# Gated linear attention with a top-two mixture of eight experts

A Trainium2 kernel in raw Bass, and a series of changes to it. Each change is traced through the code, then its result is given.

The kernel normalises 8,192 token rows in sixteen units of 512, computes router logits, keys and key norms, and turns the logits into a table of expert slots. The experts then run over 512-slot blocks whose bounds come from `starts` and `ends`, with rows gathered from `xn_dram` into `slot_rows`; a last phase runs the attention recurrence and adds the weighted expert rows. The SBUF tiles of the three phases, `early`, `mid` and `late`, reuse the same bytes, and PSUM is one tensor of eight banks. Each of the five engines runs its own program, and explicit semaphores such as `turned`, `ss_done`, `table_done`, `routed` and `len_ready` order all sharing between them.

## The inputs

The reference program's inputs, by name, type and shape:

~~~text
L0_attn_x: float32 [32, 256, 128]
L0_attn_Wq: float32 [128, 128]
L0_attn_Wk: float32 [128, 128]
L0_attn_Wv: float32 [128, 128]
L0_attn_Wf: float32 [16, 128]
L0_attn_Wg1: float32 [8, 128]
L0_attn_Wg2: float32 [128, 8]
L0_attn_ln_w: float32 [128]
L0_attn_Wo: float32 [128, 128]
L0_ffn_Wg: float32 [128, 8]
L0_ffn_bg: float32 [8]
L0_ffn_W0: float32 [8, 128, 512]
L0_ffn_b0: float32 [8, 512]
L0_ffn_W1: float32 [8, 128, 512]
L0_ffn_b1: float32 [8, 512]
L0_ffn_W2: float32 [8, 512, 128]
L0_ffn_b2: float32 [8, 128]
~~~

## The kernel

This version passes the check below. Parts that the changes do not touch are left out, as marked.

~~~python
from contextlib import ExitStack
import numpy as np
import concourse.bass as bass
from concourse import mybir
F32 = mybir.dt.float32
F32R = mybir.dt.float32r
BF16 = mybir.dt.bfloat16
I32 = mybir.dt.int32
U32 = mybir.dt.uint32
ALU = mybir.AluOpType
ACT = mybir.ActivationFunctionType
AX = mybir.AxisListType
P = 128
D = 128
H = 16
HD = D // H
SEQ = 256
T = 32 * SEQ
TILES = T // P
UNIT = 512
UNITS = T // UNIT
UT = UNIT // P
E = 8
HID = 512
HC = HID // P
BLOCK = 512
HALF = BLOCK // 2
SUBS = HALF // P
MAX_BLOCKS = 2 * T // BLOCK + E - 1
MIN_BLOCKS = 2 * T // BLOCK
TABLE = (MAX_BLOCKS + 1) * BLOCK // P
EPS = 1e-5
NORM_MIN_SQ = 1e-24
POOL_CONSTS = 6 + HD
POOL_V = (0, 2, 4, 6)
DVE_V = tuple(v for v in range(HD) if v not in POOL_V)
Q, K, V, F, L, G = range(6)
def build(nc, x, w_proj, wg1, wg2t, wot, ln_w, gate_b, w0, w1, w2, b0, b1, b2,
          ident_in, below_in, heads_in, spread_in, collect_in, center_in, iota_in, token_in, rank_in, out):
    xn_dram = nc.dram_tensor("xn_dram", [T, D], F32, kind="Internal").ap()
    y_dram = nc.dram_tensor("y_dram", [MAX_BLOCKS * BLOCK, D], F32, kind="Internal").ap()
    x_units = x.rearrange("(u j p) d -> u p j d", p=P, j=UT)
    xn_units = xn_dram.rearrange("(u j p) d -> u p j d", p=P, j=UT)
    out_units = out.rearrange("(u j p) d -> u p j d", p=P, j=UT)
    y_halves = y_dram.rearrange("(n s p) d -> n p s d", p=P, s=SUBS)
    with ExitStack() as ctx:
        def sb(name, shape, dt=F32, to=ctx):
            return to.enter_context(nc.sbuf_tensor(name, shape, dt))
        def sem(name):
            return ctx.enter_context(nc.semaphore(name))
        psum = ctx.enter_context(nc.psum_tensor("psum", [P, 8, 512], F32))
# ... lines 52 to 62 left out
        wo_c = sb("wo_c", [P, D])
        collect = sb("collect", [P, HD, P])
        spread = sb("spread", [P, HD, P], F32R)
        weight1 = sb("weight1", [P, TILES])
        weight2 = sb("weight2", [P, TILES])
        slots_u = sb("slots_u", [P, 2, TILES], U32)
        token_of = sb("token_of", [P, TABLE], U32)
        tokens_now = sb("tokens_now", [P, 2, SUBS], U32)
        slots_now = sb("slots_now", [P, 2, 2, UT], U32)
        starts = sb("starts", [P, E], I32)
        ends = sb("ends", [P, E], I32)
        k_len = sb("k_len", [P, TILES * H])
        eps_col = sb("eps_col", [P, 1])
        early = ExitStack()
        x_rows = sb("x_rows", [P, 4, UT, D], to=early)
        xn_rows = sb("xn_rows", [P, 4, UT, D], to=early)
        spread_raw = sb("spread_raw", [P, HD, P], to=early)
        proj_raw = sb("proj_raw", [P, 5, D], to=early)
        wg1_s = sb("wg1_s", [HD, D], to=early)
        wg2t_s = sb("wg2t_s", [HD, D], to=early)
        wot_s = sb("wot_s", [P, D], to=early)
        wo_l = sb("wo_l", [P, D], to=early)
        lnw_s = sb("lnw_s", [P, 1], to=early)
        center = sb("center", [P, P], to=early)
        heads = sb("heads", [P, H], to=early)
        logits_t = sb("logits_t", [E, 2, UNIT], to=early)
        zeros = sb("zeros", [P, BLOCK // P, D], to=early)
        bn = sb("bn", [P, 4, UT, 6], to=early)
        mean_var = sb("mean_var", [P, 4, UT, 2], to=early)
        std = sb("std", [P, 4, UT], to=early)
        rstd = sb("rstd", [P, 4, UT], to=early)
        k_sq = sb("k_sq", [P, 2, UNIT], to=early)
        ss = sb("ss", [P, TILES * H], to=early)
        bias_g = sb("bias_g", [P, UT, E], to=early)
        rank_c = sb("rank_c", [P, E, TILES], to=early)
        logits = sb("logits", [P, E, TILES], to=early)
        logits2 = sb("logits2", [P, E, TILES], to=early)
        eq1 = sb("eq1", [P, E, TILES], to=early)
        eq2 = sb("eq2", [P, E, TILES], to=early)
        cand1 = sb("cand1", [P, E, TILES], to=early)
# ... lines 103 to 131 left out
        tile_f = sb("tile_f", [P, 2, TILES], to=early)
        iota = sb("iota", [P, TABLE], to=early)
        token_c = sb("token_c", [P, TILES], to=early)
        below_raw = sb("below_raw", [P, P], to=early)
        below = sb("below", [P, P], BF16, to=early)
        ones_b = sb("ones_b", [P, P], BF16, to=early)
        zero_r = sb("zero_r", [P, TABLE], F32R, to=early)
        is_row = sb("is_row", [P, 4, P], F32R, to=early)
        is_tile = sb("is_tile", [P, 4, TABLE], F32R, to=early)
        early.close()
        mid = ExitStack()
        w_raw = sb("w_raw", [P, 2, 2, HID], to=mid)
        w2_s = sb("w2_s", [P, 2, HC, D], to=mid)
        slot_rows = sb("slot_rows", [P, 2, SUBS, D], to=mid)
        b0_s = sb("b0_s", [P, E * HC], to=mid)
        b1_s = sb("b1_s", [P, E * HC], to=mid)
        b2_s = sb("b2_s", [P, E * D], to=mid)
        xs_hi = sb("xs_hi", [P, 2, HALF], F32R, to=mid)
        xs_lo = sb("xs_lo", [P, 2, HALF], F32R, to=mid)
        w_hi = sb("w_hi", [P, 2, 2, HID], F32R, to=mid)
        w_lo = sb("w_lo", [P, 2, 2, HID], F32R, to=mid)
        gated = sb("gated", [P, HC, HALF], to=mid)
        hidden = sb("hidden", [P, 2, HC, HALF], to=mid)
        y_rows = sb("y_rows", [P, 2, SUBS, D], to=mid)
        mid.close()
        late = ExitStack()
        q_s = sb("q_s", [P, 2, UNIT], to=late)
        v_s = sb("v_s", [P, 2, UNIT], to=late)
        v_hi = sb("v_hi", [P, 2, UNIT], F32R, to=late)
        v_lo = sb("v_lo", [P, 2, UNIT], F32R, to=late)
        decay_t = sb("decay_t", [P, UNIT], to=late)
        decay = sb("decay", [P, 2, UNIT], to=late)
        gate_t = sb("gate_t", [P, 2, UNIT], to=late)
# ... lines 165 to 178 left out
        out_s = sb("out_s", [P, 2, UT, D], to=late)
        inv_u = sb("inv_u", [P, 2, UT * H, HD], to=late)
        late.close()
        consts_in = sem("consts_in")
        stood = sem("stood")
        early_consts = sem("early_consts")
        proj_in = sem("proj_in")
        pool_consts = sem("pool_consts")
        x_in = [sem(f"x_in{m}") for m in range(4)]
        bn_ready = sem("bn_ready")
# ... lines 189 to 192 left out
        xn_out = [sem(f"xn_out{m}") for m in range(4)]
        turned = sem("turned")
        hi_ready = sem("hi_ready")
        lo_ready = sem("lo_ready")
# ... lines 197 to 203 left out
        fold_ps = sem("fold_ps")
        fold = sem("fold")
        g_hi_ready = sem("g_hi_ready")
        folded = sem("folded")
        k_done = sem("k_done")
        k_ready = sem("k_ready")
        sq_ready = sem("sq_ready")
        ss_done = sem("ss_done")
        ss_ready = sem("ss_ready")
        len_ready = sem("len_ready")
        route = sem("route")
        gap_ready = sem("gap_ready")
# ... lines 216 to 270 left out
        FIRST_LOADS = [(ident, ident_in), (proj_raw, w_proj)]
        EARLY_LOADS = [(wg1_s, wg1), (wg2t_s, wg2t),
# ... lines 273 to 275 left out
        def wait(eng, semaphore, value):
            if not (isinstance(value, int) and value <= 0):
                eng.wait_ge(semaphore, value)
        def stand_apart(eng):
            eng.sem_inc(stood, 1)
        def units_in_pairs(eng, body):
            for u in range(4):
                body(u, u % 2, u // 2)
            with eng.Fori(2, UNITS // 2) as i:
                body(2 * i, 0, i)
                body(2 * i + 1, 1, i)
        def pipeline(eng, body):
            for u in range(4):
                body(u, u, 0)
            with eng.Fori(1, UNITS // 4) as i:
                for m in range(4):
                    body(4 * i + m, m, i)
            for u in range(UNITS, UNITS + 4):
                body(u, u % 4, u // 4)
        def back(u, m, k, n):
            return u - n, (m - n) % 4, k + (m - n) // 4
        def exists(u):
            return not isinstance(u, int) or 0 <= u < UNITS
        def units_in_steps(eng, step):
            for u in range(3):
                step(u, u % 2, u // 2, u == 0, False)
            with eng.Fori(1, UNITS // 2 - 1) as i:
                step(2 * i + 1, 1, i, False, False)
                step(2 * i + 2, 0, i + 1, False, False)
            step(UNITS - 1, 1, UNITS // 2 - 1, False, True)
        def block_range(eng, e):
            start = eng.value_load(starts[0:1, bass.ds(e, 1)], min_val=0, max_val=MAX_BLOCKS)
            end = eng.value_load(ends[0:1, bass.ds(e, 1)], min_val=1, max_val=MAX_BLOCKS)
            return start, end
        def all_blocks(eng):
            return eng.value_load(ends[0:1, E - 1:E], min_val=1, max_val=MAX_BLOCKS)
        def one(view, i):
            if isinstance(i, int):
                return view[i]
            if len(view.shape) == 4:
                return view[bass.ds(i, 1)].rearrange("u p j d -> (u p) j d")
            return view[bass.ds(i, 1)].rearrange("u p d -> (u p) d")
        block = ctx.enter_context(nc.Block())
        @block.sync
        def _(sp):
            def load_x(u, m):
                sp.dma_start(x_rows[:, m], one(x_units, u)).then_inc(x_in[m], 16)
            load_x(0, 0)
            for dst, src in FIRST_LOADS:
# ... lines 325 to 333 left out
            def store_rows(u, m):
                sp.wait_ge(xn_ready, u + 1)
                sp.dma_start(one(xn_units, u), xn_rows[:, m]).then_inc(xn_out[m], 16)
            with sp.Fori(0, UNITS // 4 - 1) as i:
                for m in range(4):
                    store_rows(4 * i + m, m)
                    load_x(4 * i + m + 4, m)
            for m in range(4):
                store_rows(UNITS - 4 + m, m)
            for m in range(4):
                sp.wait_ge(xn_out[m], 16 * (UNITS // 4))
            sp.wait_ge(zeros_out, 16 * (MAX_BLOCKS - MIN_BLOCKS))
            sp.sem_inc(rows_stored, 1)
            def load_raw(e, par):
                sp.dma_start(w_raw[:, par, 0], one(w0, e)).then_inc(raw_in[par], 16)
                sp.dma_start(w_raw[:, par, 1], one(w1, e)).then_inc(raw_in[par], 16)
            def load_w2(e, par):
                sp.dma_start(w2_s[:, par], one(w2, e)).then_inc(w2_in[par], 16)
            sp.wait_ge(turned, UNITS)
            sp.wait_ge(fold, 3)
            sp.wait_ge(folded, 2)
            sp.wait_ge(pool_consts, POOL_CONSTS)
            load_raw(0, 0)
            load_w2(0, 0)
            for dst, src in ((b0_s, b0), (b1_s, b1), (b2_s, b2)):
                sp.dma_start(dst[:], src).then_inc(bias_in, 16)
            load_raw(1, 1)
            sp.wait_ge(routed, 1)
            for h in range(2):
                sp.sem_inc(y_out[h], 16)
            with sp.Fori(0, E // 2) as pair:
                for ep in range(2):
                    e = 2 * pair + ep
                    start, end = block_range(sp, e)
                    sp.wait_ge(down_done, 2 * start + 2)
                    load_w2((e + 1) % E, 1 - ep)
                    sp.wait_ge(w_split, e + 1)
                    load_raw((e + 2) % E, ep)
                    with sp.Fori(start, end) as b:
                        for h in range(2):
                            sp.wait_ge(y_ready, 2 * b + h + 3)
# ... lines 375 to 384 left out
            def load_res(u, par):
                wait(sp, attn_x_ready, UT * (u - 1))
                sp.dma_start(x_res[:, par], one(x_units, u)).then_inc(res_in[par], 16)
            def store(u, par):
                sp.wait_ge(sum_ready, u + 1)
                sp.dma_start(one(out_units, u), out_s[:, par]).then_inc(out_out[par], 16)
            load_res(0, 0)
            load_res(1, 1)
            with sp.Fori(0, UNITS // 2 - 1) as i:
                for par in range(2):
                    store(2 * i + par, par)
                    load_res(2 * i + par + 2, par)
            store(UNITS - 2, 0)
            store(UNITS - 1, 1)
            for par in range(2):
                sp.wait_ge(out_out[par], 16 * (UNITS // 2))
        @block.gpsimd
        def _(pool):
            pool.memset(zeros[:], 0.0).then_inc(zeros_ready, 1)
            pool.memset(ones_b[:], 1.0).then_inc(pool_consts, 1)
            pool.memset(ones_e[:], 1.0).then_inc(pool_consts, 1)
            pool.memset(not_first[:, :, 1:TILES], 1.0).then_inc(pool_consts, 1)
            pool.memset(not_first[:, :, 0:1], 0.0).then_inc(pool_consts, 1)
            pool.wait_ge(zeros_ready, 1)
            pool.tensor_copy(zero_r[:], zeros[:].rearrange("p j d -> p (j d)")[:, 0:TABLE]).then_inc(pool_consts, 1)
            pool.wait_ge(consts_in, 16 * len(EARLY_LOADS))
            pool.tensor_copy(below[:], below_raw[:]).then_inc(pool_consts, 1)
            for v in range(HD):
                pool.tensor_copy(spread[:, v], spread_raw[:, v]).then_inc(pool_consts, 1)
            pool.wait_ge(routed, 1)
            pool.wait_ge(turned, UNITS)
            pool.wait_ge(rows_stored, 1)
            total = all_blocks(pool)
            with pool.Fori(0, total + 1) as b:
                for h in range(2):
                    pool.wait_ge(xs_turned, 2 * b + h + 1)
                    at = bass.ds((2 * b + h) * SUBS, SUBS)
                    pool.tensor_copy(tokens_now[:, h], token_of[:, at]).then_inc(tokens_ready, 1)
                    pool.wait_ge(tokens_ready, 2 * b + h + 1)
                    stand_apart(pool)
                    for s in range(SUBS):
                        pool.indirect_dma_start(slot_rows[:, h, s], None, xn_dram,
                                                bass.IndirectOffsetOnAxis(tokens_now[:, h, s:s + 1], 0)
                                                ).then_inc(rows_in[h], 16)
            pool.wait_ge(experts_over, 1)
            def add_rows(u, par):
                pool.wait_ge(y_scaled, 2 * UT * (u + 1))
                wait(pool, sum_ready, u - 1)
                pool.tensor_tensor(y12[:, par], y1[:, par], y2[:, par], ALU.add).then_inc(y12_ready, 1)
            def step(u, par, k, first, last):
# ... lines 435 to 437 left out
                for n, v in enumerate(POOL_V):
                    pool.wait_ge(state_ready, HD * u + v + 1)
                    wait(pool, collected, HD * u + v - 3)
                    pool.tensor_tensor(q_state[:, v % 4], state[:, v % 4], q_s[:, par], ALU.mult
                                       ).then_inc(qs_pool, 1)
                    for choice, rows in ((0, y1), (1, y2)):
                        pool.indirect_dma_start(
                            rows[:, par, n], None, y_dram,
                            bass.IndirectOffsetOnAxis(slots_now[:, par, choice, n:n + 1], 0),
                        ).then_inc(y_in[par], 16)
# ... lines 448 to 450 left out
            units_in_steps(pool, step)
            add_rows(UNITS - 1, 1)
        @block.scalar
        def _(act):
            act.wait_ge(early_consts, 1)
            def std_of(u, m):
                act.wait_ge(stats_ready, u + 1)
                wait(act, rstd_ready, u - 3)
                act.activation(std[:, m], mean_var[:, m, :, 1], ACT.Sqrt, bias=eps_col[:, 0:1]
                               ).then_inc(std_ready, 1)
            def high_part(u, par):
                act.wait_ge(turned, u + 1)
                stand_apart(act)
                act.activation(x_hi[:, bass.ds(UNIT * u, UNIT)], bank[par][:, :], ACT.Copy).then_inc(hi_ready, 1)
            def logits_row(u, par):
                act.wait_ge(logits_t_done, u + 1)
                wait(act, logits_done, u - 1)
                act.activation(logits_t[:, par], bank[2 + par][0:E, :], ACT.Copy).then_inc(logits_t_ready, 1)
            def step_1(u, m, k):
                if exists(u):
                    std_of(u, m)
                if exists(u - 1):
                    high_part(u - 1, (m - 1) % 2)
                if exists(u - 2):
                    logits_row(u - 2, m % 2)
            pipeline(act, step_1)
            def key_unit(u, par, k):
                act.wait_ge(k_done, u + 1)
                stand_apart(act)
                act.activation(keys[:, bass.ds(UNIT * u, UNIT)], bank[2 + par][:, :], ACT.Silu).then_inc(k_ready, 1)
                act.wait_ge(k_ready, u + 1)
                wait(act, ss_done, u - 1)
                stand_apart(act)
                act.activation(k_sq[:, par], keys[:, bass.ds(UNIT * u, UNIT)], ACT.Square).then_inc(sq_ready, 1)
            for u in range(4):
                key_unit(u, u % 2, u // 2)
            act.wait_ge(gap_ready, 1)
            act.activation(e_gap[:], gap[:], ACT.Exp).then_inc(gap_exp, 1)
            with act.Fori(2, UNITS // 2) as i:
                key_unit(2 * i, 0, i)
                key_unit(2 * i + 1, 1, i)
            act.wait_ge(ss_ready, 2)
            act.activation(k_len[:], ss[:], ACT.Sqrt).then_inc(len_ready, 1)
            act.wait_ge(routed, 1)
            act.wait_ge(bias_in, 48)
            def xs_high_part(n, h):
                act.wait_ge(xs_turned, n + 3)
                act.activation(xs_hi[:, h], bank[6 + h][:, 0:HALF], ACT.Copy).then_inc(xs_hi_ready, 1)
            def weights_high_part(s, par, k):
                act.wait_ge(raw_in[par], 32 * (k + 1))
                for i in range(2):
                    act.activation(w_hi[:, par, i], w_raw[:, par, i], ACT.Copy).then_inc(w_hi_ready, 1)
            weights_high_part(0, 0, 0)
            for h in range(2):
                xs_high_part(h, h)
            with act.Fori(0, E // 2) as pair:
                for ep in range(2):
                    e = 2 * pair + ep
                    start, end = block_range(act, e)
                    act.wait_ge(down_done, 2 * start + 2)
                    weights_high_part(e + 1, 1 - ep, pair + ep)
                    with act.Fori(start, end) as b:
                        for h in range(2):
                            for c in range(HC):
# ... lines 515 to 523 left out
            def head(u, par):
                wait(act, o_ready, u - 1)
                stand_apart(act)
                act.activation(inv_u[:, par], inv_norm[:, bass.ds(UT * H * u, UT * H)].unsqueeze(2)
                               .broadcast_to([P, UT * H, HD]), ACT.Copy).then_inc(inv_ready_u, 1)
                act.wait_ge(proj_done, 4 * u + 1)
                act.activation(q_s[:, par], bank[0][:, :], ACT.Silu).then_inc(proj_read, 1)
# ... lines 531 to 553 left out
            def step(u, par, k, first, last):
                if not first:
                    tail(u - 1, 1 - par, k if par else k - 1)
                if not last:
                    head(u + 1, 1 - par)
            units_in_steps(act, step)
            tail(UNITS - 1, 1, UNITS // 2 - 1)
        @block.vector
        def _(dve):
# ... lines 563 to 565 left out
            dve.wait_ge(proj_in, 16 * len(FIRST_LOADS))
            dve.tensor_copy(proj_hi[:, 0:G], proj_raw[:]).then_inc(fold, 1)
            dve.wait_ge(fold, 1)
            dve.tensor_tensor(proj_lo[:, 0:G], proj_raw[:], proj_hi[:, 0:G].bitcast(F32), sub).then_inc(fold, 1)
            def statistics(u, m, k):
                dve.wait_ge(x_in[m], 16 * (k + 1))
                wait(dve, xn_ready, u - 3)
                for j in range(UT):
                    ins = dve.bn_stats(bn[:, m, j], x_rows[:, m, j])
                ins.then_inc(bn_ready, 1)
            def means(u, m):
                dve.wait_ge(bn_ready, u + 1)
                stand_apart(dve)
                for j in range(UT):
                    ins = dve.bn_aggr(mean_var[:, m, j], bn[:, m, j])
                ins.then_inc(stats_ready, 1)
            def inverse_std(u, m):
                dve.wait_ge(std_ready, u + 1)
                dve.reciprocal(rstd[:, m], std[:, m]).then_inc(rstd_ready, 1)
            def norm_rows(u, m, k):
                dve.wait_ge(rstd_ready, u + 1)
                wait(dve, turned, u - 3)
                wait(dve, xn_out[m], 16 * k)
                for j in range(UT):
                    ins = dve.tensor_scalar(xn_rows[:, m, j], x_rows[:, m, j], mean_var[:, m, j, 0:1],
                                            rstd[:, m, j:j + 1], sub, mul)
                ins.then_inc(xn_ready, 1)
            def low_part(u, par):
                at = bass.ds(UNIT * u, UNIT)
                dve.wait_ge(hi_ready, u + 1)
                dve.tensor_tensor(x_lo[:, at], bank[par][:, :], x_hi[:, at].bitcast(F32), sub).then_inc(lo_ready, 1)
            def take_logits(u, par):
                dve.wait_ge(logits_done, u + 1)
                dve.tensor_tensor(logits[:, :, bass.ds(UT * u, UT)].rearrange("p e j -> p j e"),
                                  logits_ps[par].rearrange("p (j e) -> p j e", e=E), bias_g[:], add
                                  ).then_inc(logits_ready, 1)
# ... lines 602 to 616 left out
            def fold_weights():
                dve.wait_ge(consts_in, 16 * len(EARLY_LOADS))
                dve.tensor_scalar(wo_l[:], wot_s[:], lnw_s[:, 0:1], None, mul).then_inc(fold, 1)
                dve.wait_ge(fold_ps, 2)
                dve.tensor_copy(proj_hi[:, G], bank[7][:, 0:D]).then_inc(g_hi_ready, 1)
                dve.wait_ge(g_hi_ready, 1)
                dve.tensor_tensor(proj_lo[:, G], bank[7][:, 0:D], proj_hi[:, G].bitcast(F32), sub).then_inc(folded, 1)
                dve.tensor_copy(wo_c[:], bank[7][:, D:2 * D]).then_inc(folded, 1)
            pipeline(dve, step_1)
            n_route = [0]
            def step_done(ins):
                n_route[0] += 1
                ins.then_inc(route, 1)
                dve.wait_ge(route, n_route[0])
            def over_experts(a):
                return a.unsqueeze(1).broadcast_to([P, E, TILES])
            dve.wait_ge(pool_consts, POOL_CONSTS)
            dve.wait_ge(logits_ready, UNITS + 2)
            source = logits
            for top, eq, cand, first_e, pick in ((top1, eq1, cand1, first1, one1), (top2, eq2, cand2, first2, one2)):
                step_done(dve.tensor_reduce(top[:], source[:].rearrange("p e t -> p t e"), AX.X, ALU.max))
                if source is logits2:
                    step_done(dve.tensor_tensor(gap[:], top2[:], top1[:], sub))
                    dve.sem_inc(gap_ready, 1)
                step_done(dve.tensor_tensor(eq[:], source[:], over_experts(top[:]), ALU.is_equal))
                step_done(dve.tensor_tensor(cand[:], eq[:], rank_c[:], mul))
                step_done(dve.tensor_reduce(first_e[:], cand[:].rearrange("p e t -> p t e"), AX.X, ALU.max))
                step_done(dve.tensor_tensor(pick[:], cand[:], over_experts(first_e[:]), ALU.is_equal))
                if source is logits:
# ... lines 646 to 649 left out
            dve.wait_ge(gap_exp, 1)
            step_done(dve.tensor_scalar(e_sum[:], e_gap[:], 1.0, None, add))
            step_done(dve.reciprocal(weight1[:], e_sum[:]))
            step_done(dve.tensor_tensor(weight2[:], e_gap[:], weight1[:], mul))
# ... lines 654 to 661 left out
            step_done(dve.tensor_reduce(blocks_of[:], over[:], AX.X, add))
            step_done(dve.tensor_scalar(blocks_min[:], blocks_of[:], 1.0, None, ALU.max))
            step_done(dve.tensor_tensor_scan(end_f[:], ones_e[:], blocks_min[:], 0.0, mul, add))
            step_done(dve.tensor_tensor(start_f[:], end_f[:], blocks_min[:], sub))
# ... lines 666 to 668 left out
            step_done(dve.tensor_tensor(place_b[:].rearrange("p e t -> p (e t)"), bank[0][:, :],
                                        place_a[:].rearrange("p e t -> p (e t)"), add))
            step_done(dve.scalar_tensor_tensor(out=place[:], in0=start_f[:].unsqueeze(2).broadcast_to([P, E, TILES]),
                                               scalar=float(BLOCK), in1=place_b[:], op0=mul, op1=add))
            for choice, pick, picked in ((0, one1, picked1), (1, one2, picked2)):
                step_done(dve.tensor_tensor(picked[:], pick[:], place[:], mul))
                step_done(dve.tensor_reduce(slots_f[:, choice], picked[:].rearrange("p e t -> p t e"), AX.X, add))
            step_done(dve.tensor_copy(slots_u[:], slots_f[:]))
            step_done(dve.tensor_scalar(row_u[:], slots_u[:], P - 1, None, ALU.bitwise_and))
            step_done(dve.tensor_scalar(tile_u[:], slots_u[:], 7, None, ALU.logical_shift_right))
            step_done(dve.tensor_copy(row_f[:], row_u[:]))
            step_done(dve.tensor_copy(tile_f[:], tile_u[:]))
            def one_hots(u, par, k):
                for m in range(2 * UT):
                    j, choice, buf = m // 2, m % 2, m % 4
                    t = UT * u + j
                    row, tile = (a[:, choice, bass.ds(t, 1)] for a in (row_f, tile_f))
                    wait(dve, onehot_used, 2 * UT * u + m - 3)
                    dve.tensor_scalar(is_row[:, buf], iota[:, 0:P], row, None, ALU.is_equal).then_inc(onehot_ready, 1)
                    dve.tensor_scalar(is_tile[:, buf], iota[:], tile, token_c[:, bass.ds(t, 1)],
                                      ALU.is_equal, mul).then_inc(onehot_ready, 1)
            units_in_pairs(dve, one_hots)
            dve.wait_ge(ss_done, UNITS)
            for i in range(2):
                dve.tensor_scalar(ss[:, 512 * i:512 * i + 512], bank[5 + i][:, :], NORM_MIN_SQ, None, ALU.max
                                  ).then_inc(ss_ready, 1)
            dve.wait_ge(table_done, 1)
            dve.tensor_scalar(token_of[:], bank[7][:, 0:TABLE], float(T // 2), None, add).then_inc(routed, 1)
            dve.wait_ge(routed, 1)
            dve.wait_ge(len_ready, 1)
            dve.wait_ge(bias_in, 48)
            dve.sem_inc(hidden_ready, HC)
            dve.sem_inc(y_ready, 2)
            def split_weights(s, par):
                for i in range(2):
                    dve.wait_ge(w_hi_ready, 2 * s + i + 1)
                    ins = dve.tensor_tensor(w_lo[:, par, i], w_raw[:, par, i], w_hi[:, par, i].bitcast(F32), sub)
                ins.then_inc(w_split, 1)
            def xs_low_part(n, h):
                dve.wait_ge(xs_hi_ready, n + 1)
                dve.tensor_tensor(xs_lo[:, h], bank[6 + h][:, 0:HALF], xs_hi[:, h].bitcast(F32), sub
                                  ).then_inc(xs_ready, 1)
            split_weights(0, 0)
            for h in range(2):
                xs_low_part(h, h)
            with dve.Fori(0, E // 2) as pair:
                for ep in range(2):
                    e = 2 * pair + ep
# ... lines 717 to 720 left out
                    split_weights(e + 1, 1 - ep)
                    with dve.Fori(start, end) as b:
                        for h in range(2):
                            dve.wait_ge(down_done, 2 * b + h + 1)
# ... lines 725 to 731 left out
                        for h in range(2):
# ... lines 733 to 735 left out
                            dve.wait_ge(y_out[h], 16 * b + 16)
                            for s in range(SUBS):
                                ins = dve.tensor_tensor(y_rows[:, h, s], bank[4 + h][:, D * s:D * s + D],
                                                        b2_s[:, bass.ds(D * e, D)], add)
                            ins.then_inc(y_ready, 1)
            dve.wait_ge(experts_over, 1)
            def head(u, par):
                wait(dve, o_ready, u - 1)
                dve.wait_ge(decay_ready, u + 1)
                for s in range(UNIT // SEQ):
                    dve.memset(decay[:, par, SEQ * s:SEQ * s + 1], 0.0).then_inc(decay_reset, 1)
                dve.wait_ge(v_hi_ready, u + 1)
                dve.tensor_tensor(v_lo[:, par], v_s[:, par], v_hi[:, par].bitcast(F32), sub).then_inc(v_lo_ready, 1)
                dve.wait_ge(inv_turned, u + 1)
                dve.tensor_tensor(k_n[:, par], bank[7][:, :], keys[:, bass.ds(UNIT * u, UNIT)], mul
                                  ).then_inc(kn_ready, 1)
            def statistics_o(u, par):
                dve.wait_ge(o_turned, u + 1)
                wait(dve, std_o_ready, u - 1)
                wait(dve, var_ready, UT * u)
                for j in range(UT):
                    dve.bn_stats(bn_o[:, j], bank[5][:, D * j:D * j + D]).then_inc(bn_o_ready, 1)
                dve.wait_ge(bn_o_ready, UT * (u + 1))
                stand_apart(dve)
                for j in range(UT):
                    dve.bn_aggr(mv_o[:, par, j], bn_o[:, j]).then_inc(var_ready, 1)
# ... lines 762 to 775 left out
            def step(u, par, k, first, last):
# ... lines 777 to 779 left out
                for v in range(HD):
# ... lines 781 to 791 left out
                    if v == HD // 2 and not first:
                        statistics_o(u - 1, 1 - par)
                dve.wait_ge(collected, HD * u + HD)
                dve.scalar_tensor_tensor(out=o_s[:, par], in0=gate_t[:, par], scalar=1.0, in1=bank[4][:, :],
                                         op0=add, op1=mul).then_inc(o_ready, 1)
# ... lines 797 to 801 left out
            units_in_steps(dve, step)
            statistics_o(UNITS - 1, 1)
            sum_up(UNITS - 1, 1, UNITS // 2 - 1)
        @block.tensor
        def _(pe):
            def product3(out_ps, w_h, w_l, x_h, x_l):
                pe.matmul(out_ps, w_h, x_h, start=True, stop=False)
                pe.matmul(out_ps, w_h, x_l, start=False, stop=False)
                return pe.matmul(out_ps, w_l, x_h, start=False, stop=True)
            def fold_weights():
                pe.wait_ge(consts_in, 16 * len(EARLY_LOADS))
                pe.matmul(bank[7][:, 0:D], wg1_s[:], wg2t_s[:], start=True, stop=True).then_inc(fold_ps, 1)
                pe.wait_ge(fold, 3)
                pe.matmul(bank[7][:, D:2 * D], center[:], wo_l[:], start=True, stop=True).then_inc(fold_ps, 1)
            def unit_product(out_ps, which, u):
                at = bass.ds(UNIT * u, UNIT)
                return product3(out_ps, proj_hi[:, which], proj_lo[:, which], x_hi[:, at], x_lo[:, at])
            def logits_columns(u, par):
                pe.wait_ge(lo_ready, u + 1)
                wait(pe, logits_t_ready, u - 1)
                unit_product(bank[2 + par], L, u).then_inc(logits_t_done, 1)
            def logits_back(u, par):
                pe.wait_ge(logits_t_ready, u + 1)
                pe.wait_ge(logits_ready, u + 1)
                stand_apart(pe)
                for j in range(UT):
                    ins = pe.transpose(logits_ps[par][:, E * j:E * j + E], logits_t[:, par, P * j:P * j + P],
                                       ident[0:E, 0:E])
                ins.then_inc(logits_done, 1)
            def turn_rows(u, m):
                pe.wait_ge(xn_ready, u + 1)
                wait(pe, lo_ready, u - 1)
                for j in range(UT):
                    ins = pe.transpose(bank[m % 2][:, P * j:P * j + P], xn_rows[:, m, j], ident[:])
                ins.then_inc(turned, 1)
            def step_1(u, m, k):
                if exists(u - 1):
                    turn_rows(u - 1, (m - 1) % 4)
                if exists(u - 2):
                    logits_columns(u - 2, m % 2)
                if exists(u - 3):
                    logits_back(u - 3, (m - 3) % 2)
                if isinstance(u, int) and u == 3:
                    fold_weights()
            pe.wait_ge(proj_in, 16 * len(FIRST_LOADS))
            pe.wait_ge(fold, 2)
            pipeline(pe, step_1)
            def sums_of_squares(u, par):
                pe.wait_ge(sq_ready, u + 1)
                if isinstance(u, int) and u == 0:
                    pe.wait_ge(logits_ready, UNITS + 2)
                for j in range(UT):
                    ins = pe.matmul(squares_ps[:, bass.ds(H * (UT * u + j), H)], k_sq[:, par, P * j:P * j + P],
                                    heads[:], start=True, stop=True)
                ins.then_inc(ss_done, 1)
            def keys_of(u, par, k):
                wait(pe, k_ready, u - 1)
                unit_product(bank[2 + par], K, u).then_inc(k_done, 1)
                if not (isinstance(u, int) and u == 0):
                    sums_of_squares(u - 1, 1 - par)
            pe.wait_ge(logits_t_ready, UNITS)
            pe.wait_ge(consts_in, 16 * len(EARLY_LOADS))
            for u in range(4):
                keys_of(u, u % 2, u // 2)
            with pe.Fori(2, UNITS // 4) as i:
                keys_of(2 * i, 0, i)
                keys_of(2 * i + 1, 1, i)
            pe.wait_ge(pool_consts, POOL_CONSTS)
            pe.wait_ge(chosen_ready, 1)
            chosen_flat = chosen[:].rearrange("p e t -> p (e t)")
            pe.matmul(bank[0], below[:], chosen_flat, start=True, stop=True)
            pe.matmul(bank[1], ones_b[:], chosen_flat, start=True, stop=True).then_inc(counts_done, 1)
            pe.wait_ge(folded, 2)
            table_ps = bank[7][:, 0:TABLE]
            pe.matmul(table_ps, zero_r[:, 0:P], zero_r[:], start=True, stop=False)
            def table_unit(u):
                for m in range(2 * UT):
                    pe.wait_ge(onehot_ready, 2 * (2 * UT * u + m + 1))
                    pe.matmul(table_ps, is_row[:, m % 4], is_tile[:, m % 4], start=False, stop=False
                              ).then_inc(onehot_used, 1)
            with pe.Fori(0, UNITS // 4) as i:
                for par in range(2):
                    table_unit(4 * i + 2 * par)
                    keys_of(UNITS // 2 + 2 * i + par, par, None)
                    table_unit(4 * i + 2 * par + 1)
            sums_of_squares(UNITS - 1, 1)
            pe.matmul(table_ps, zero_r[:, 0:P], zero_r[:], start=False, stop=True).then_inc(table_done, 1)
            pe.wait_ge(routed, 1)
            pe.wait_ge(len_ready, 1)
            pe.sem_inc(xs_turned, 2)
            pe.sem_inc(down_done, 2)
            def turn_slots(b, h):
                pe.wait_ge(rows_in[h], 32 * b + 32)
                for s in range(SUBS):
                    ins = pe.transpose(bank[6 + h][:, P * s:P * s + P], slot_rows[:, h, s], ident[:])
                ins.then_inc(xs_turned, 1)
            def up(b, h, ep):
                pe.wait_ge(xs_ready, 2 * b + h + 1)
                for c in range(HC):
                    n = (2 * b + h) * HC + c
                    pe.wait_ge(hidden_ready, n + 1)
                    for which, out_ps in ((1, g_ps[c]), (0, h_ps[c])):
                        cols = slice(P * c, P * c + P)
                        ins = product3(out_ps, w_hi[:, ep, which, cols], w_lo[:, ep, which, cols],
                                       xs_hi[:, h], xs_lo[:, h])
                    ins.then_inc(up_done, 1)
            def down(b, h, ep):
                n = 2 * b + h
                pe.wait_ge(hidden_ready, HC * n + 2 * HC)
                pe.wait_ge(y_ready, n + 1)
                for s in range(SUBS):
                    for c in range(HC):
                        ins = pe.matmul(bank[4 + h][:, D * s:D * s + D], hidden[:, h, c, P * s:P * s + P],
                                        w2_s[:, ep, c], start=(c == 0), stop=(c == HC - 1))
                ins.then_inc(down_done, 1)
            for h in range(2):
                turn_slots(0, h)
            with pe.Fori(0, E // 2) as pair:
                for ep in range(2):
                    e = 2 * pair + ep
# ... lines 922 to 924 left out
                    stand_apart(pe)
                    with pe.Fori(start, end) as b:
                        up(b, 0, ep)
                        up(b, 1, ep)
# ... lines 929 to 933 left out
            def head(u, par):
                for i, which in enumerate((Q, V, F, G)):
                    wait(pe, proj_read, 4 * u + i - 1)
                    unit_product(bank[i % 2], which, u).then_inc(proj_done, 1)
                pe.wait_ge(inv_ready_u, u + 1)
                wait(pe, kn_ready, u)
                for j in range(UT):
                    rows = inv_u[:, par, H * j:H * j + H].rearrange("p h k -> p (h k)")
                    ins = pe.transpose(bank[7][:, P * j:P * j + P], rows, ident[:])
                ins.then_inc(inv_turned, 1)
            def spread_v(u, par, v):
                if v == 0:
                    pe.wait_ge(v_lo_ready, u + 1)
                wait(pe, kv_ready, HD * u + v - 1)
                pe.matmul(bank[2 + v % 2], spread[:, v], v_hi[:, par], start=True, stop=False)
                pe.matmul(bank[2 + v % 2], spread[:, v], v_lo[:, par], start=False, stop=True
                          ).then_inc(spread_done, 1)
            def collect_v(u, v):
                if v in POOL_V:
                    pe.wait_ge(qs_pool, len(POOL_V) * u + POOL_V.index(v) + 1)
                else:
                    pe.wait_ge(qs_dve, len(DVE_V) * u + DVE_V.index(v) + 1)
                if v == 0:
                    wait(pe, o_ready, u)
                pe.matmul(bank[4], collect[:, v], q_state[:, v % 4], start=(v == 0), stop=(v == HD - 1)
                          ).then_inc(collected, 1)
            def tail(u, par):
                pe.wait_ge(o_ready, u + 1)
                wait(pe, var_ready, UT * u)
                for j in range(UT):
                    ins = pe.transpose(bank[5][:, D * j:D * j + D], o_s[:, par, P * j:P * j + P], ident[:])
                ins.then_inc(o_turned, 1)
                wait(pe, attn_x_ready, UT * u)
                for j in range(UT):
                    ins = pe.matmul(bank[6][:, D * j:D * j + D], o_s[:, par, P * j:P * j + P], wo_c[:],
                                    start=True, stop=True)
                ins.then_inc(out_done, 1)
            def step(u, par, k, first, last):
                spread_v(u, par, 0)
                spread_v(u, par, 1)
                for v in range(HD):
                    collect_v(u, v)
                    if v + 2 < HD:
                        spread_v(u, par, v + 2)
                if not last:
                    head(u + 1, 1 - par)
                tail(u, par)
            head(0, 0)
            units_in_steps(pe, step)
def kernel(L0_attn_x, L0_attn_Wq, L0_attn_Wk, L0_attn_Wv, L0_attn_Wf, L0_attn_Wg1, L0_attn_Wg2, L0_attn_ln_w,
# ... lines 984 to 1027 left out
    for name, array in arrays.items():
        given[f"in_{name}"] = np.ascontiguousarray(array)
        args[name] = nc.dram_tensor(f"in_{name}", array.shape, mybir.dt.from_np(array.dtype),
                                    kind="ExternalInput").ap()
    args["out"] = nc.dram_tensor("out_rows", (T, D), F32, kind="ExternalOutput").ap()
# ... lines 1033 to 1036 left out
~~~

## The check

Each version is built for the chip and then run in the instruction-level simulator with its race detector on. The run must end, and the outputs must be finite and agree with the reference within bounds. A version can fail by a data race (a PSUM bank conflict among them), a semaphore race, a deadlock, NaN or inf, wrong values, a read of memory that it has not written, or a refusal by the build. The simulator fills memory that was never written with NaN and refuses most reads of bytes that still belong to an earlier tile.

## Change 1, to the kernel above

~~~diff
--- before.py
+++ after.py
@@ -349,16 +349,13 @@
                 sp.dma_start(w_raw[:, par, 1], one(w1, e)).then_inc(raw_in[par], 16)
             def load_w2(e, par):
                 sp.dma_start(w2_s[:, par], one(w2, e)).then_inc(w2_in[par], 16)
-            sp.wait_ge(turned, UNITS)
-            sp.wait_ge(fold, 3)
-            sp.wait_ge(folded, 2)
-            sp.wait_ge(pool_consts, POOL_CONSTS)
+            sp.wait_ge(routed, 1)
+            sp.wait_ge(len_ready, 1)
             load_raw(0, 0)
             load_w2(0, 0)
             for dst, src in ((b0_s, b0), (b1_s, b1), (b2_s, b2)):
                 sp.dma_start(dst[:], src).then_inc(bias_in, 16)
             load_raw(1, 1)
-            sp.wait_ge(routed, 1)
             for h in range(2):
                 sp.sem_inc(y_out[h], 16)
             with sp.Fori(0, E // 2) as pair:
~~~

The change replaces the sync engine's four waits on `turned`, `fold`, `folded` and `pool_consts` before the first weight loads with waits on `routed` and `len_ready`, and drops the later `routed` wait. Two things are to be checked: whether the two new waits cover every reader of the `early` bytes under `w_raw` and the bias tiles, and whether `routed` and `len_ready` are reached without `raw_in` or `bias_in`.

By the printed shapes `w_raw` takes 8,192 bytes exactly over `x_rows`; `w2_s`, `b0_s` and `b1_s` lie on `xn_rows`, and `b2_s` runs from `xn_rows` into `spread_raw`. The vector engine reads `x_rows`, the tensor engine's `turn_rows` and the stores read `xn_rows`, and gpsimd reads `spread_raw`. The write of `token_of` that raises `routed` follows `dve.wait_ge(pool_consts, POOL_CONSTS)`, whose 14 includes all eight `spread_raw` copies, and `dve.wait_ge(table_done, 1)`. The Trainium skill's page "PSUM — Partial Sum Buffer" makes the VectorE queue strict FIFO and matmuls complete in program order, so every `norm_rows` and `turn_rows` is over. Sync itself awaited each `xn_out[m]`.

`routed` needs `table_done` and `ss_done` at 16; `len_ready` needs `ss_ready` at 2. The scalar and vector engines reach `bias_in` or `raw_in` waits only after raising `len_ready` and `routed`, and the tensor engine's table loop needs neither. Sync raised `rows_stored` earlier, so no circle forms, and `starts` is still loaded behind `routed`.

Verdict: it passes the check.

Result: the version passed the check.

## Change 2, to the kernel above

~~~diff
--- before.py
+++ after.py
@@ -861,11 +861,8 @@
                     sums_of_squares(u - 1, 1 - par)
             pe.wait_ge(logits_t_ready, UNITS)
             pe.wait_ge(consts_in, 16 * len(EARLY_LOADS))
-            for u in range(4):
-                keys_of(u, u % 2, u // 2)
-            with pe.Fori(2, UNITS // 4) as i:
-                keys_of(2 * i, 0, i)
-                keys_of(2 * i + 1, 1, i)
+            units_in_pairs(pe, keys_of)
+            sums_of_squares(UNITS - 1, 1)
             pe.wait_ge(pool_consts, POOL_CONSTS)
             pe.wait_ge(chosen_ready, 1)
             chosen_flat = chosen[:].rearrange("p e t -> p (e t)")
~~~

The change makes the tensor engine run `keys_of` over all units and a closing `sums_of_squares` before the counting matmuls, keeping the later table loop as printed. Two things are to be checked: whether the vector engine reads final sums from `bank[5 + i]` given the `k_sq` contents and `ss_done` count, and whether `key_unit` gets past `gap_ready` while the tensor engine waits on `sq_ready`.

`units_in_pairs(pe, keys_of)` visits units 0 to 15; units 1 to 15 each sum the unit before, and the closing call sums unit 15, so `ss_done` is 16 before the counting matmuls. The kept table loop repeats `keys_of` for units 8 to 15, then runs `sums_of_squares(UNITS - 1, 1)`, writing columns 960 to 1023, in `bank[6]`.

After its last one-hot the vector engine's `dve.wait_ge(ss_done, UNITS)` is already met, so the clamp with `i` = 1 reads `bank[6]`. The tensor engine, released by `onehot_ready` at 256, finishes the table and writes `bank[6]` in those trailing sums, held only by `sq_ready`, long at 16. Nothing orders that read against that write in one bank. The repeats also put `k_sq` of units 14 and 15 into the columns of units 7 to 13, but outputs are compared only at the end, so the bank collision comes first.

`gap_ready` follows vector steps on `logits`, which await no `sq_ready`, so `key_unit` proceeds past it and no circle forms there.

Verdict: it fails with a data race.

Result: the version failed with a data race.

~~~text
PsumBankConflict: PSUM bank conflict (core 0): PE WRITE(psum) and the earlier DVE READ(psum) both use PSUM bank 6, partitions 0-31, and nothing orders them: the earlier instruction is DVE instruction #542 and engine PE is only synchronized with DVE instructions through #540. Two engines may not access one 2048-byte PSUM bank within the same 32-partition quadrant at the same time, reads included and whether or not their bytes overlap (here partitions 0-127 on DVE and 0-127 on PE): the bank is one single-ported RAM per partition and the hardware does not arbitrate. On trn2 the NEFF runs to completion and NRT reports TRAINIUM_NC_ERROR_TYPE_PSUM_COLLISION (NRT_EXEC_COMPLETED_WITH_ERR, code 1004), a colliding read can return corrupted data and a colliding Activation or DVE write is mostly dropped; measured for every pairing of a PE write, an Activation read or write and a DVE read or write in one block, clean across quadrants and across banks. Order the two with a semaphore wait, or put them on different banks. (neuron-cc's scheduler fences such pairs, in a pass concourse does not run; Tile serializes the accesses to each PSUM bank.)
[cut]
~~~

## Change 3, to the kernel above

~~~diff
--- before.py
+++ after.py
@@ -358,7 +358,6 @@
             for dst, src in ((b0_s, b0), (b1_s, b1), (b2_s, b2)):
                 sp.dma_start(dst[:], src).then_inc(bias_in, 16)
             load_raw(1, 1)
-            sp.wait_ge(routed, 1)
             for h in range(2):
                 sp.sem_inc(y_out[h], 16)
             with sp.Fori(0, E // 2) as pair:
~~~

The change removes the sync engine's wait on `routed` that stood between `load_raw(1, 1)` and the `y_out` increments. Two things are to be checked: whether the remaining waits let `w_raw`, `w2_s` and the bias tiles overwrite only `early` bytes that are no longer read, and whether `block_range(sp, e)` loads `starts` and `ends` only after the vector engine has written them.

The loads put `w_raw` over `x_rows`, `w2_s`, `b0_s` and `b1_s` over `xn_rows`, and `b2_s` over `xn_rows` and `spread_raw`. They still follow `turned` at 16, which counts the transposes of `xn_rows` and implies `xn_ready`, the `xn_out` waits for the stores, and `pool_consts` at 14, which counts the eight `spread_raw` copies. The deleted line stood after the loads, so this place holds.

Next, sync raises `y_out` and enters `block_range(sp, e)`, whose first `value_load` reads `starts`. Sync's four waits cover row transposes, weight folding and constants. The vector engine's routing starts only behind the same `pool_consts` wait and `dve.wait_ge(logits_ready, UNITS + 2)`; the last unit's logits come through `high_part`, `low_part` and `logits_columns`, all after its `turned`. Block starts exist only from `start_f`, behind seventeen printed `step_done` operations, each awaited, and a wait on `gap_exp`. In that time sync issues eight `dma_start` calls, which wait for nothing. It therefore loads `starts` before any write of it.

Verdict: it reads memory that it has not written, or goes out of bounds.

Result: the version read memory that it had not written, or went out of bounds.

~~~text
RuntimeError: Attempt to read data for sbuf tensor starts (id: 22) accessed memory that's uninitialized
~~~

## Change 4, on top of change 1

~~~diff
--- before.py
+++ after.py
@@ -74,9 +74,6 @@
         k_len = sb("k_len", [P, TILES * H])
         eps_col = sb("eps_col", [P, 1])
         early = ExitStack()
-        x_rows = sb("x_rows", [P, 4, UT, D], to=early)
-        xn_rows = sb("xn_rows", [P, 4, UT, D], to=early)
-        spread_raw = sb("spread_raw", [P, HD, P], to=early)
         proj_raw = sb("proj_raw", [P, 5, D], to=early)
         wg1_s = sb("wg1_s", [HD, D], to=early)
         wg2t_s = sb("wg2t_s", [HD, D], to=early)
@@ -85,8 +82,11 @@
         lnw_s = sb("lnw_s", [P, 1], to=early)
         center = sb("center", [P, P], to=early)
         heads = sb("heads", [P, H], to=early)
+        spread_raw = sb("spread_raw", [P, HD, P], to=early)
         logits_t = sb("logits_t", [E, 2, UNIT], to=early)
         zeros = sb("zeros", [P, BLOCK // P, D], to=early)
+        x_rows = sb("x_rows", [P, 4, UT, D], to=early)
+        xn_rows = sb("xn_rows", [P, 4, UT, D], to=early)
         bn = sb("bn", [P, 4, UT, 6], to=early)
         mean_var = sb("mean_var", [P, 4, UT, 2], to=early)
         std = sb("std", [P, 4, UT], to=early)
@@ -141,15 +141,15 @@
         early.close()
         mid = ExitStack()
         w_raw = sb("w_raw", [P, 2, 2, HID], to=mid)
+        w_hi = sb("w_hi", [P, 2, 2, HID], F32R, to=mid)
+        w_lo = sb("w_lo", [P, 2, 2, HID], F32R, to=mid)
         w2_s = sb("w2_s", [P, 2, HC, D], to=mid)
-        slot_rows = sb("slot_rows", [P, 2, SUBS, D], to=mid)
         b0_s = sb("b0_s", [P, E * HC], to=mid)
         b1_s = sb("b1_s", [P, E * HC], to=mid)
         b2_s = sb("b2_s", [P, E * D], to=mid)
+        slot_rows = sb("slot_rows", [P, 2, SUBS, D], to=mid)
         xs_hi = sb("xs_hi", [P, 2, HALF], F32R, to=mid)
         xs_lo = sb("xs_lo", [P, 2, HALF], F32R, to=mid)
-        w_hi = sb("w_hi", [P, 2, 2, HID], F32R, to=mid)
-        w_lo = sb("w_lo", [P, 2, 2, HID], F32R, to=mid)
         gated = sb("gated", [P, HC, HALF], to=mid)
         hidden = sb("hidden", [P, 2, HC, HALF], to=mid)
         y_rows = sb("y_rows", [P, 2, SUBS, D], to=mid)
@@ -356,6 +356,7 @@
             for dst, src in ((b0_s, b0), (b1_s, b1), (b2_s, b2)):
                 sp.dma_start(dst[:], src).then_inc(bias_in, 16)
             load_raw(1, 1)
+            sp.wait_ge(routed, 1)
             for h in range(2):
                 sp.sem_inc(y_out[h], 16)
             with sp.Fori(0, E // 2) as pair:
@@ -479,13 +480,9 @@
                 wait(act, ss_done, u - 1)
                 stand_apart(act)
                 act.activation(k_sq[:, par], keys[:, bass.ds(UNIT * u, UNIT)], ACT.Square).then_inc(sq_ready, 1)
-            for u in range(4):
-                key_unit(u, u % 2, u // 2)
+            units_in_pairs(act, key_unit)
             act.wait_ge(gap_ready, 1)
             act.activation(e_gap[:], gap[:], ACT.Exp).then_inc(gap_exp, 1)
-            with act.Fori(2, UNITS // 2) as i:
-                key_unit(2 * i, 0, i)
-                key_unit(2 * i + 1, 1, i)
             act.wait_ge(ss_ready, 2)
             act.activation(k_len[:], ss[:], ACT.Sqrt).then_inc(len_ready, 1)
             act.wait_ge(routed, 1)
@@ -675,6 +672,10 @@
             step_done(dve.tensor_scalar(tile_u[:], slots_u[:], 7, None, ALU.logical_shift_right))
             step_done(dve.tensor_copy(row_f[:], row_u[:]))
             step_done(dve.tensor_copy(tile_f[:], tile_u[:]))
+            dve.wait_ge(ss_done, UNITS)
+            for i in range(2):
+                dve.tensor_scalar(ss[:, 512 * i:512 * i + 512], bank[5 + i][:, :], NORM_MIN_SQ, None, ALU.max
+                                  ).then_inc(ss_ready, 1)
             def one_hots(u, par, k):
                 for m in range(2 * UT):
                     j, choice, buf = m // 2, m % 2, m % 4
@@ -685,10 +686,6 @@
                     dve.tensor_scalar(is_tile[:, buf], iota[:], tile, token_c[:, bass.ds(t, 1)],
                                       ALU.is_equal, mul).then_inc(onehot_ready, 1)
             units_in_pairs(dve, one_hots)
-            dve.wait_ge(ss_done, UNITS)
-            for i in range(2):
-                dve.tensor_scalar(ss[:, 512 * i:512 * i + 512], bank[5 + i][:, :], NORM_MIN_SQ, None, ALU.max
-                                  ).then_inc(ss_ready, 1)
             dve.wait_ge(table_done, 1)
             dve.tensor_scalar(token_of[:], bank[7][:, 0:TABLE], float(T // 2), None, add).then_inc(routed, 1)
             dve.wait_ge(routed, 1)
@@ -858,11 +855,8 @@
                     sums_of_squares(u - 1, 1 - par)
             pe.wait_ge(logits_t_ready, UNITS)
             pe.wait_ge(consts_in, 16 * len(EARLY_LOADS))
-            for u in range(4):
-                keys_of(u, u % 2, u // 2)
-            with pe.Fori(2, UNITS // 4) as i:
-                keys_of(2 * i, 0, i)
-                keys_of(2 * i + 1, 1, i)
+            units_in_pairs(pe, keys_of)
+            sums_of_squares(UNITS - 1, 1)
             pe.wait_ge(pool_consts, POOL_CONSTS)
             pe.wait_ge(chosen_ready, 1)
             chosen_flat = chosen[:].rearrange("p e t -> p (e t)")
~~~

The change reorders `early` and `mid` tiles, adds a `routed` wait, moves the `ss` clamps before `one_hots`, and runs all key units before the exponential and counting matmuls, keeping the table loop's `keys_of` calls. Two things are to be checked: whether the clamps read `bank[5 + i]` before those calls write `squares_ps` again, and whether each moved `mid` tile is written after the last access to the `early` bytes beneath.

`ss_done` reaches 16 with the closing `sums_of_squares`, each unit having written 64 of 1,024 columns. The clamps wait for that 16, read `bank[5]` and `bank[6]`, and only then does `one_hots` issue. The table loop opens with `table_unit(0)`, which waits for `onehot_ready` at 2; VectorE's queue is strict FIFO per the Trainium skill's page "PSUM — Partial Sum Buffer", so the clamps are over before `keys_of(8)` rewrites `squares_ps`. `k_len` comes from `ss`, so the repeated sums do not reach it.

`w_raw` now covers `proj_raw` through `heads` and part of `spread_raw`; `w2_s` lies inside `xn_rows`; `b2_s` runs through `rstd` into `k_sq`. Sync loads them after `routed`, behind `table_done` and so the last reads of `heads` and `k_sq`, and `len_ready`, behind the scalar engine's earlier work. `slot_rows`, bytes 33,024 to 35,072, lies inside `k_sq`, and gpsimd waits for `routed`. `w_hi`, `w_lo`, `xs_hi` and `xs_lo` are written after `bias_in` reaches 48, from loads issued behind both semaphores and sync's `xn_out` and `zeros_out` waits.

Verdict: it passes the check.

Result: the version passed the check.

## Change 5, on top of change 4

~~~diff
--- before.py
+++ after.py
@@ -356,7 +356,6 @@
             for dst, src in ((b0_s, b0), (b1_s, b1), (b2_s, b2)):
                 sp.dma_start(dst[:], src).then_inc(bias_in, 16)
             load_raw(1, 1)
-            sp.wait_ge(routed, 1)
             for h in range(2):
                 sp.sem_inc(y_out[h], 16)
             with sp.Fori(0, E // 2) as pair:
@@ -410,7 +409,7 @@
             for v in range(HD):
                 pool.tensor_copy(spread[:, v], spread_raw[:, v]).then_inc(pool_consts, 1)
             pool.wait_ge(routed, 1)
-            pool.wait_ge(turned, UNITS)
+            pool.wait_ge(len_ready, 1)
             pool.wait_ge(rows_stored, 1)
             total = all_blocks(pool)
             with pool.Fori(0, total + 1) as b:
~~~

The change removes the sync engine's `routed` wait before the `y_out` increments and has gpsimd wait on `len_ready` instead of `turned` before its gathers. Two things are to be checked: whether the sync engine's loads of `starts` and `ends` stay ordered after the vector engine's writes, and whether gathers into `slot_rows` begin only after the last access to the `early` bytes beneath it.

In the version it starts from, `sp.wait_ge(routed, 1)` and `sp.wait_ge(len_ready, 1)` stand before `load_raw(0, 0)`. `routed` is raised by the vector write of `token_of`, after the routing steps that produce the block bounds. Sync's program reaches `block_range(sp, e)` only past that first wait, so the removed second wait asked for a count already met, and the loads of `starts` and `ends` stay ordered.

`k_sq` occupies bytes 32,480 to 36,576 and `slot_rows` 33,024 to 35,072, wholly inside it. The scalar engine writes `k_sq`, with `sq_ready` at 16 awaited by the tensor engine; the last reader is the trailing `sums_of_squares(UNITS - 1, 1)`, ahead of `table_done`, which the vector engine awaits before `routed`. Gpsimd still waits for `routed`. `turn_rows` of unit 15 also precedes `table_done` on the tensor engine, so `turned` is implied, and `rows_stored` guards `xn_dram`. `len_ready` comes from the `ACT.Sqrt` on `ss`, which needs `gap_ready` and two clamps but no gather, so the new wait closes no circle.

Verdict: it passes the check.

Result: the version passed the check.

## Change 6, on top of change 4

~~~diff
--- before.py
+++ after.py
@@ -356,7 +356,6 @@
             for dst, src in ((b0_s, b0), (b1_s, b1), (b2_s, b2)):
                 sp.dma_start(dst[:], src).then_inc(bias_in, 16)
             load_raw(1, 1)
-            sp.wait_ge(routed, 1)
             for h in range(2):
                 sp.sem_inc(y_out[h], 16)
             with sp.Fori(0, E // 2) as pair:
@@ -410,7 +409,7 @@
             for v in range(HD):
                 pool.tensor_copy(spread[:, v], spread_raw[:, v]).then_inc(pool_consts, 1)
             pool.wait_ge(routed, 1)
-            pool.wait_ge(turned, UNITS)
+            pool.wait_ge(len_ready, 1)
             pool.wait_ge(rows_stored, 1)
             total = all_blocks(pool)
             with pool.Fori(0, total + 1) as b:
@@ -865,17 +864,12 @@
             pe.wait_ge(folded, 2)
             table_ps = bank[7][:, 0:TABLE]
             pe.matmul(table_ps, zero_r[:, 0:P], zero_r[:], start=True, stop=False)
-            def table_unit(u):
+            def table_unit(u, par, k):
                 for m in range(2 * UT):
                     pe.wait_ge(onehot_ready, 2 * (2 * UT * u + m + 1))
                     pe.matmul(table_ps, is_row[:, m % 4], is_tile[:, m % 4], start=False, stop=False
                               ).then_inc(onehot_used, 1)
-            with pe.Fori(0, UNITS // 4) as i:
-                for par in range(2):
-                    table_unit(4 * i + 2 * par)
-                    keys_of(UNITS // 2 + 2 * i + par, par, None)
-                    table_unit(4 * i + 2 * par + 1)
-            sums_of_squares(UNITS - 1, 1)
+            units_in_pairs(pe, table_unit)
             pe.matmul(table_ps, zero_r[:, 0:P], zero_r[:], start=False, stop=True).then_inc(table_done, 1)
             pe.wait_ge(routed, 1)
             pe.wait_ge(len_ready, 1)
~~~

The change drops the sync engine's later `routed` wait, has gpsimd wait on `len_ready` instead of `turned`, and reduces the table loop to `units_in_pairs(pe, table_unit)` without `keys_of` or `sums_of_squares`. Two things are to be checked: whether `table_unit` visits every unit in the order in which `one_hots` signals `onehot_ready`, and whether `ss_done` reaches `UNITS` with every column of `squares_ps` written.

`one_hots` and `table_unit` both run under `units_in_pairs`: units 0 to 3, then pairs 4 and 5 up to 14 and 15, each with `m` from 0 to 7. A one-hot pair raises `onehot_ready` by 2, and its matmul waits for `2 * (2 * UT * u + m + 1)`, ending at 256 for 128 matmuls. Pair number n reuses slot `m % 4` after `onehot_used` reaches n - 3, so the matmul four places back has finished. All 128 products accumulate in `bank[7]` between the two zero matmuls.

The version it starts from runs `units_in_pairs(pe, keys_of)` and a closing sum before the counting matmuls: fifteen calls from units 1 to 15 plus one gives `ss_done` 16. Each call writes 4 × 16 = 64 columns at `H * (UT * u + j)`, so all 1,024 are filled before the clamps pass `dve.wait_ge(ss_done, UNITS)`. The removed calls ran after those clamps, so `ss` took nothing from them. Sync still has `routed` before `load_raw(0, 0)`, and gpsimd's `routed` implies `turned`, because `turn_rows` precedes `table_done`.

Verdict: it passes the check.

Result: the version passed the check.
